# A change to a kernel

A Trainium2 kernel in raw Bass. Each change is traced through the code before it is run; then its result is given, and at the end why.

## The inputs

The reference program's inputs, by name, type and shape:

~~~text
x: float32 [8, 128, 128]
cond_1024: float32 [8, 128]
fside_Bx1x1024x16_0: float32 [8, 1, 128, 16]
L0_cond_router_W: float32 [256, 8]
L0_cond_router_bias: float32 [8]
L0_cond_w1: float32 [128, 256]
L0_cond_w3: float32 [128, 256]
L0_cond_w2: float32 [256, 128]
L0_cond_W1e: float32 [8, 128, 128]
L0_cond_W2e: float32 [8, 128, 128]
L0_ffn_router_w: float32 [8, 128]
L0_ffn_w1: float32 [128, 1536]
L0_ffn_w2: float32 [1536, 128]
L1_cond_W_z: float32 [128, 128]
L1_cond_U_z: float32 [128, 128]
L1_cond_C_z: float32 [128, 128]
L1_cond_b_z: float32 [128]
L1_cond_W_r: float32 [128, 128]
L1_cond_U_r: float32 [128, 128]
L1_cond_C_r: float32 [128, 128]
L1_cond_b_r: float32 [128]
L1_cond_W: float32 [128, 128]
L1_cond_U: float32 [128, 128]
L1_cond_C: float32 [128, 128]
L1_cond_b: float32 [128]
L1_ffn_W1: float32 [8, 128, 512]
L1_ffn_b1: float32 [8, 512]
L1_ffn_W2: float32 [8, 512, 128]
L1_ffn_b2: float32 [8, 128]
L1_ffn_gate_w: float32 [128, 8]
L1_ffn_gate_b: float32 [8]
L1_ffn_temperature: float32 []
L2_cond_W: float32 [128, 128]
L2_cond_fc_bias: float32 [128]
L2_ffn_gate_w: float32 [128, 8]
L2_ffn_gate_b: float32 [8]
L2_ffn_w1: float32 [8, 128, 512]
L2_ffn_b1: float32 [8, 512]
L2_ffn_w2: float32 [8, 512, 128]
L2_ffn_b2: float32 [8, 128]
L3_cond_Wx: float32 [128, 128]
L3_cond_Wh: float32 [128, 128]
L3_cond_b: float32 [128]
L3_ffn_P_w: float32 [64, 128]
L3_ffn_U1: float32 [12, 64]
L3_ffn_U2: float32 [12, 64]
L3_ffn_U3: float32 [12, 64]
L3_ffn_W1: float32 [12, 512, 128]
L3_ffn_W2: float32 [12, 128, 512]
L3_ffn_b2: float32 [12, 128]
~~~

## The kernel

This version passes the check below. Parts that the changes do not touch are left out, as marked.

~~~python
from contextlib import ExitStack
import concourse.bass as bass
from concourse import mybir
F32 = mybir.dt.float32
F32R = mybir.dt.float32r
ALU = mybir.AluOpType
ACT = mybir.ActivationFunctionType
AX = mybir.AxisListType
P = 128
B, T, D = 8, 128, 128
CT = 32
CHUNKS = T // CT
N = CT * B
TILES = N // P
E = 8
E3 = 12
NR3 = 3
F = 512
Q = F // P
# ... lines 20 to 25 left out
L0_UNITS = [("C", i, 0) for i in range(6)]
for k in range(1, CHUNKS):
    for u in L0_LATE if k == CHUNKS - 1 else L0_EARLY:
        L0_UNITS += [(u[0], int(u[1]), k if u[0] == "C" else k - 1)]
L0_UNITS += [("F", i, CHUNKS - 1) for i in range(6)]
# ... lines 31 to 33 left out
GRU_SLOT = L0_UNITS.index(("F", 5, 0)) + 5
def layer_units(stream, k, first=0, last=LU):
    return [(stream, i, k) for i in range(first, last)]
UNITS = L0_UNITS[:-HOLD] + layer_units("A", 0) + L0_UNITS[-HOLD:]
UNITS += layer_units("B", 0, 0, LU - HOLD)
for k in range(1, CHUNKS):
    UNITS += layer_units("A", k) + layer_units("B", k - 1, LU - HOLD)
    UNITS += layer_units("B", k, 0, LU - HOLD if k < CHUNKS - 1 else LU)
SLOTS = len(UNITS) + 2
AT = {u: n for n, u in enumerate(UNITS)}
A_START = AT["A", 0, 0]
C3 = AT["A", 0, CHUNKS - 1]
# ... lines 46 to 53 stand in the diff
def fills_y(u):
    return u[0] in "CF" and u[:2] != ("C", 0) or u[0] in "AB" and u[1] % 2 == 1
DOWNS = [n for n, u in enumerate(UNITS) if fills_y(u)]
def gru_steps(n):
    if n >= A_START:
        return [n - A_START + CT] if n - A_START < (CHUNKS - 1) * CT else []
    return []
def beat(n, quarter):
    g = 4 * (n - GRU_SLOT) + quarter
    if not GRU_SLOT <= n < A_START or g // 3 >= CT or g % 3 == 2:
# ... lines 64 to 72 left out
    stream, i, k = unit(n)
    return [("logits0", k)] if (stream, i) == ("A", 0) else [("logits1", k)] if (stream, i) == ("B", 0) else []
def x_mid(n):
    names = [(name, unit(n - lag)[2]) for name, lag, place in (
        ("c", 4, ("C", 5)), ("f", 4, ("F", 5)), ("logits", 5, ("C", 5)), ("sum0", 3, ("A", LU - 1)),
# ... lines 78 to 87 left out
X += [("sum1", CHUNKS - 1)]
M_PRO, M_L3 = 2, 3
Y_L3 = 2 * E3 // 4
def m_of(*name):
    return M_PRO + X.index(name)
# ... lines 93 to 95 left out
def routed(l, k):
    return 2 * k + l + 1 + ((l, k) == (1, CHUNKS - 1))
def at(start, n):
    return slice(start, start + n)
def made_by_act(n):
    return sum(stream in "FAB" or stream == "C" and i > 1 for stream, i, c in UNITS[:n + 1])
class OwnOrder:
    def __init__(self, engine, sem):
        self.engine, self.sem, self.n = engine, sem, 0
    def __call__(self, instruction):
        instruction.then_inc(self.sem, 1)
        self.n += 1
        self.engine.wait_ge(self.sem, self.n)
def adaln_ffn_program(nc, a, out):
    with ExitStack() as ctx:
        def sb(name, shape, dtype=F32, scope=ctx):
            return scope.enter_context(nc.sbuf_tensor(name, shape, dtype))
        def parts(name, shape):
            return sb(name + "_hi", shape, F32R), sb(name + "_lo", shape, F32R)
        def psum(name):
            return ctx.enter_context(nc.psum_tensor(name, [P, 512], F32))
        def sem(name):
            return ctx.enter_context(nc.semaphore(name))
# ... lines 119 to 145 left out
        xT = h3[:, B:]
# ... lines 147 to 152 left out
        c0 = (l2_in, sb("c0_odd", [P, N]))
        l1_x, l2_x = parts("l1_x", [P, N]), parts("l2_x", [P, N])
        gated = sb("gated", [P, 4, 512])
        acc_a = sb("acc_a", [P, TILES, D])
        acc_b = sb("acc_b", [P, TILES, D])
        zr_s = sb("zr_s", [P, 2, B])
        rh = sb("rh", [P, B])
        zh = sb("zh", [P, B])
        keep = sb("keep", [P, B])
        cand = sb("cand", [P, B])
        fresh = sb("fresh", [P, B])
        NG = TILES * NR3 * E3
# ... lines 165 to 170 stand in the diff
        with ExitStack() as layers:
            with ExitStack() as raw:
                l2_up_raw = sb("l2_up_raw", [P, E, F], scope=raw)
            l2_up_lo = sb("l2_up_lo", [P, E, F], F32R, scope=layers)
            l2_dn = sb("l2_dn", [P, E, Q, D], scope=layers)
        scaled = [sb("scaled_hi", [P, E3, N], F32R), None]
        hid3 = [sb("hid3_hi", [P, 2, 512], F32R), None]
        scaled[1] = sb("scaled_lo", [P, E3, N], F32R)
        hid3[1] = sb("hid3_lo", [P, 2, 512], F32R)
        with ExitStack() as layers:
            with ExitStack() as raw:
                l1_up_raw = sb("l1_up_raw", [P, E, F], scope=raw)
            l1_up_lo = sb("l1_up_lo", [P, E, F], F32R, scope=layers)
            l1_up_hi = sb("l1_up_hi", [P, E, F], F32R, scope=layers)
            l1_dn = sb("l1_dn", [P, E, Q, D], scope=layers)
        with ExitStack() as raw:
            w2_raw = sb("w2_raw", [P, E3, D // 32, Q, 32], scope=raw)
            l3_dn_turned = sb("l3_dn_turned", [P, E3, Q, D], scope=raw)
# ... lines 189 to 203 stand in the diff
            pair_bias = sb("pair_bias", [40, 4 * D], scope=early)
            cond_pair = sb("cond_pair", [40, D], scope=early)
            l0f_rw_in = sb("l0f_rw_in", [E, D], scope=early)
            b1_in = sb("b1_in", [2 * E * Q, P], scope=early)
            l2_w_in = sb("l2_w_in", [P, P], scope=early)
            l3_p_in = sb("l3_p_in", [DA, D], scope=early)
        l2_up_hi = sb("l2_up_hi", [P, E, F], F32R)
        l3_bc = sb("l3_bc", [P, E3, N])
# ... lines 212 to 245 left out
        dw1 = nc.dram_tensor("dw1", (CHUNKS, E3, N), F32, kind="Internal").ap()
        U = [psum("U0"), psum("U1")]
        Y = [psum("Y0"), psum("Y1")]
# ... lines 249 to 251 left out
        ident_made, consts = sem("ident_made"), sem("consts")
        ld_first, ld_l0f = sem("ld_first"), sem("ld_l0f")
        ld_x, ld_small, ld_l0, ld_late = sem("ld_x"), sem("ld_small"), sem("ld_l0"), sem("ld_late")
        ld_w13, ld_bias, third_ready = sem("ld_w13"), sem("ld_bias"), sem("third_ready")
        ld_l1, ld_l2, ld_w1, ld_w2 = sem("ld_l1"), sem("ld_l2"), sem("ld_w1"), [sem(f"ld_w2_{third}") for third in range(E3 // 4)]
        u_full = sem("u_full")
        x_turned, x_first, x_rest = sem("x_turned"), sem("x_first"), sem("x_rest")
        y_full, y_free = sem("y_full"), sem("y_free")
        m_full, m_free = sem("m_full"), sem("m_free")
# ... lines 261 to 266 stand in the diff
        l1_split, z_scaled, pre_full, l2_gelu = sem("l1_split"), sem("z_scaled"), sem("pre_full"), sem("l2_gelu")
        up_hi, up_split = sem("up_hi"), (sem("l1_up_split"), sem("l2_up_split"))
        pair_ready, gru_scaled = sem("pair_ready"), sem("gru_scaled")
        w1_turned, w1_hi, w1_split, w2_hi = sem("w1_turned"), sem("w1_hi"), sem("w1_split"), sem("w2_hi")
        w2_turned, w2_split = sem("w2_turned"), sem("w2_split")
        zeros, scaled_odd = sem("zeros"), sem("scaled_odd")
        soft_gap, soft_tanh, comb_ready = sem("soft_gap"), sem("soft_tanh"), sem("comb_ready")
        combT_ready = sem("combT_ready")
        dw_stored, dw_loaded, weighted_full = sem("dw_stored"), sem("dw_loaded"), sem("weighted_full")
        scaled_hi, scaled_all = sem("scaled_hi"), sem("scaled_all")
        l3_hid_hi, l3_hid_all = sem("l3_hid_hi"), sem("l3_hid_all")
        relu_done = sem("relu_done")
        rnn_pre, rnn_h = sem("rnn_pre"), sem("rnn_h")
        l3_consts, l3_ready, out_done = sem("l3_consts"), sem("l3_ready"), sem("out_done")
        dve_own, pool_own = sem("dve_own"), sem("pool_own")
        W13_LOADS, L0_LOADS, L0F_LOADS, L12_LOADS, W1_LOADS, W2_LOADS = 2, 3, 2, 2, 4, 4
# ... lines 283 to 315 left out
            (gate_w[:, 0, :], a["L1_ffn_gate_w"]),
            (gate_w[:, 1, :], a["L2_ffn_gate_w"]),
            (rnn_b[:, :], a["L3_cond_b"].unsqueeze(1)),
            (rnn_w[:, 0, :], a["L3_cond_Wx"]),
            (rnn_w[:, 1, :], a["L3_cond_Wh"]),
        ]
        bias_loads = [(b2[l][at(32 * b, E), :], a[f"L{l + 1}_ffn_b2"]) for l in range(2) for b in range(P // 32)]
        bias_loads += [(l3_b2[at(32 * b, E3), :], a["L3_ffn_b2"]) for b in range(P // 32)]
# ... lines 324 to 329 stand in the diff
        @block.sync
        def _(sp):
            sp.dma_start(x_in, a["x"].rearrange("b t d -> t b d")).then_inc(ld_x, 16)
            sp.dma_start(l0_w13[:, 0, :], a["L0_cond_w1"]).then_inc(ld_w13, 16)
            sp.dma_start(l0_w13[:, 1, :], a["L0_cond_w3"]).then_inc(ld_w13, 16)
            for dst, src in first_loads:
                sp.dma_start(dst, src).then_inc(ld_first, 16)
            sp.dma_start(l0_up[:, :, :], a["L0_cond_W1e"].rearrange("e c h -> c e h")).then_inc(ld_l0, 16)
            sp.dma_start(l0_w2[:, :, :], a["L0_cond_w2"].rearrange("(q p) d -> p q d", p=P)).then_inc(ld_l0, 16)
            sp.dma_start(l0_dn[:, :, :], a["L0_cond_W2e"].rearrange("e h c -> h e c")).then_inc(ld_l0, 16)
            sp.dma_start(l0f_up[:, :], a["L0_ffn_w1"]).then_inc(ld_l0f, 16)
            sp.dma_start(l0f_dn[:, :, :], a["L0_ffn_w2"].rearrange("(q p) d -> p q d", p=P)).then_inc(ld_l0f, 16)
            for dst, src in address_loads:
                sp.dma_start(dst, src).then_inc(ld_small, 16)
            sp.dma_start(l1_up_raw[:, :, :], a["L1_ffn_W1"].rearrange("e d f -> d e f")).then_inc(ld_l1, 16)
            sp.wait_ge(zeros, 4)
            for dst, src in late_loads:
                sp.dma_start(dst, src).then_inc(ld_late, 16)
# ... lines 348 to 350 left out
            for b in range(W1_LOADS):
                sp.dma_start(stage[at(b * 32, 32), :].rearrange("p (j d) -> p j d", d=32),
                             a["L3_ffn_W1"].rearrange("e (j p) d -> p (e j) d", p=32)[:, :, at(b * 32, 32)]).then_inc(ld_w1, 16)
            for dst, src in bias_loads:
                sp.dma_start(dst, src).then_inc(ld_bias, 16)
            sp.wait_ge(u_full, AT["A", LU - 1, CHUNKS - 1] + 1)
            for third in range(E3 // 4):
                for b in range(W2_LOADS):
                    sp.dma_start(w2_raw[at(b * 32, 32), at(third * 4, 4), :, :, :].rearrange("p e j q h -> p (e j) (q h)"),
                                 a["L3_ffn_W2"].rearrange("e (j o) h -> o (e j) h", o=32)
                                 [:, at(third * 16, 16), at(b * P, P)]).then_inc(ld_w2[third], 16)
            def spread_weights(c):
                sp.wait_ge(comb_ready, 2 * CHUNKS + c + (c > 0))
                for b in range(P // 32):
                    sp.dma_start(dw1[c, :, :].rearrange("e (i b t) -> e i b t", i=TILES, t=32)[:, :, b, :],
                                 turned[at(b * 32, E3), :, :]).then_inc(dw_stored, 16)
# ... lines 367 to 369 left out
                else:
                    sp.wait_ge(u_full, AT["B", 0, CHUNKS - 1] + 1)
# ... lines 372 to 374 left out
            for c in range(CHUNKS):
                if c < CHUNKS - 1:
# ... lines 377 to 382 left out
            sp.wait_ge(out_done, CHUNKS * B * 16)
        @block.gpsimd
        def _(pool):
# ... lines 386 to 407 left out
                                   base=0, pattern=[[-32, P // 32]], channel_multiplier=1))
            own(pool.affine_select(out=group_mask[:, :], in_=group_mask[:, :], compare_op=ALU.is_ge, fill=0.0,
                                   base=31, pattern=[[32, P // 32]], channel_multiplier=-1))
            rm = rank_mask[:, 0:B]
            own(pool.affine_select(out=rm, in_=rm, compare_op=ALU.is_ge, fill=0.0,
                                   base=0, pattern=[[-R, B]], channel_multiplier=1))
            pool.affine_select(out=rm, in_=rm, compare_op=ALU.is_ge, fill=0.0,
                               base=R - 1, pattern=[[R, B]], channel_multiplier=-1).then_inc(consts, 1)
# ... lines 416 to 421 stand in the diff
            own(nc.gpsimd.tensor_copy(pair_w[0:40, :], pair_bias[:, :]))
            nc.gpsimd.tensor_tensor(out=pair_w[32:40, :], in0=pair_bias[32:40, :], in1=pair_w[32:40, :],
                                    op=ALU.subtract).then_inc(pair_ready, 1)
            pool.wait_ge(pair_ready, 1)
# ... lines 426 to 438 stand in the diff
                    pool.wait_ge(gru_h, step)
                pool.wait_ge(gru_gates, 2 * step + 2)
                own(nc.gpsimd.tensor_scalar(zh[:, :], zr_s[:, 0, :], -0.5, 0.5, ALU.mult, ALU.add))
# ... lines 442 to 447 stand in the diff
            def scaled_low(c, j):
                pool.wait_ge(scaled_hi, c * (E3 // 2) + j + 1)
                if c == 0:
                    pool.wait_ge(y_full, DOWNS.index(AT["B", 2 * j + 1, CHUNKS - 1]) + 1)
                source = weighted if c else l3_weighted
                nc.gpsimd.tensor_tensor(out=scaled[1][:, 2 * j:2 * j + 2, :].rearrange("p e n -> p (e n)"),
                                        in0=source[:, j % 2, :],
                                        in1=scaled[0][:, 2 * j:2 * j + 2, :].rearrange("p e n -> p (e n)"),
                                        op=ALU.subtract).then_inc(scaled_all, 1)
            def hidden_low(c, half):
                pool.wait_ge(l3_hid_hi, 2 * c + half + 1)
                nc.gpsimd.tensor_tensor(out=hid3[1][:, half, :], in0=gated[:, half, :], in1=hid3[0][:, half, :],
                                        op=ALU.subtract).then_inc(l3_hid_all, 1)
            for j in POOL_FIRST:
                scaled_low(0, j)
            for c in range(CHUNKS - 1):
# ... lines 464 to 467 left out
            for half in range(2):
                hidden_low(CHUNKS - 1, half)
        @block.scalar
        def _(sc):
            sc.wait_ge(ident_made, 1)
            nc.scalar.activation(table[:, :], ident[:, 0:1], ACT.Tanh)
            def load_small(loads):
                for dst, src in loads:
                    sc.dma_start(dst, src).then_inc(ld_small, 16)
            sc.wait_ge(zeros, 1)
            load_small(small_loads[:9])
            def sigmoid_c():
                sc.wait_ge(m_free, M_PRO)
                nc.scalar.activation(sig_a[:, 0:T * B // P * E], score[:, 0:T * B // P * E], ACT.Sigmoid).then_inc(l0_sig, 1)
            def mid_copies(n):
                if n == MID_SLOT + 1:
                    m = bank_of("mid", 0)
                    sc.wait_ge(m_full, m_of("mid", 0) + 1)
                    nc.scalar.activation(l2_uT[:, :], m[:, 0:P], ACT.Copy)
                    nc.scalar.activation(l2_wT[:, :], m[:, P:2 * P], ACT.Copy).then_inc(m_free, 1)
                if n == MID_SLOT + 2:
                    m = bank_of("mid", 2)
                    sc.wait_ge(m_full, m_of("mid", 2) + 1)
                    sc.wait_ge(m_free, m_of("mid", 1) + 1)
                    nc.scalar.activation(b1T[:, :], m[:, 0:2 * E * Q], ACT.Copy)
                    nc.scalar.activation(l3_pT[:, :], m[:, 128:128 + DA], ACT.Copy)
                    nc.scalar.activation(l3_uT[:, :], m[0:DA, 256:256 + NR3 * E3], ACT.Copy).then_inc(m_free, 1)
            def gru_gates_of(step):
                sc.wait_ge(gru_zr, 2 * step + 1)
                nc.scalar.activation(zr_s[:, 1, :], HH[:, at(step % CT * B, B)], ACT.Tanh, scale=0.5).then_inc(gru_gates, 1)
                sc.wait_ge(gru_zr, 2 * step + 2)
                nc.scalar.activation(zr_s[:, 0, :], ZR[:, at(step % CT * B, B)], ACT.Tanh, scale=0.5).then_inc(gru_gates, 1)
            def gru_cand_of(step):
                sc.wait_ge(gru_hh, step + 1)
                nc.scalar.activation(cand[:, :], HH[:, at(N + step % CT * B, B)], ACT.Tanh).then_inc(gru_cand, 1)
            def rnn_step(step):
                sc.wait_ge(rnn_pre, step + 1)
                nc.scalar.activation(h3[:, at((step + 1) * B, B)], ZR[:, at(step % CT * B, B)], ACT.Tanh,
                                     bias=rnn_b[:, 0:1]).then_inc(rnn_h, 1)
            def hidden(n):
                stream, i, k = unit(n)
                if (stream, i) == ("C", 1) or not stream:
                    return
                sc.wait_ge(u_full, n + 1)
                if (stream, i) == ("C", 0):
                    nc.scalar.activation(act[:, :], U[n % 2][:, :], ACT.Tanh, scale=0.5).then_inc(e_full, 1)
                elif stream == "C":
                    nc.scalar.activation(gated[:, n % 4, :], U[n % 2][:, :], ACT.Gelu).then_inc(ga_full, 1)
                elif stream == "F":
# ... lines 517 to 523 left out
            def square_l0(n):
                stream, i, k = unit(n)
                if stream == "F":
                    sc.wait_ge(relu_done, k * 6 + i + 1)
                    nc.scalar.activation(gated[:, n % 4, :], relu[:, i % 2, :], ACT.Square).then_inc(ga_full, 1)
            def sigmoid_l0(n):
                if n in SIG_SLOT:
                    sc.wait_ge(m_free, m_of("logits", SIG_SLOT.index(n)) + 1)
# ... lines 532 to 534 left out
            def softmax_tanh(count, n, r=R12):
                sc.wait_ge(soft_gap, count)
                nc.scalar.activation(r[1][:, 0:n], r[5][:, 0:n], ACT.Tanh, scale=0.5).then_inc(soft_tanh, 1)
            def routing(n):
# ... lines 539 to 541 left out
                if n == L3_SCORE + 2:
                    softmax_tanh(2 * CHUNKS, TILES * NR3 * E3, R3)
            def l2_input(n):
                if unit(n - 4)[:2] == ("A", LU - 1):
                    k = unit(n - 4)[2]
                    sc.wait_ge(pre_full, k + 1)
                    nc.scalar.activation(l2_in[:, :], bank_of("zp", k)[:, 0:N], ACT.Gelu).then_inc(l2_gelu, 1)
            def up_high(n):
                for l in range(2):
                    if n not in UP_HI_SLOTS[l]:
                        continue
                    e = UP_HI_SLOTS[l].index(n)
                    if e == 0:
                        sc.wait_ge((ld_l1, ld_l2)[l], 16 * L12_LOADS)
# ... lines 556 to 561 stand in the diff
                nc.scalar.activation(scaled[0][:, 2 * j:2 * j + 2, :].rearrange("p e n -> p (e n)"), l3_weighted[:, j % 2, :],
                                     ACT.Copy).then_inc(scaled_hi, 1)
            def l3_high(n):
                if n - 1 in AHEAD:
                    scaled_first_high(AHEAD.index(n - 1))
                if n in W1_SLOTS:
                    e = W1_SLOTS.index(n)
                    sc.wait_ge(w1_turned, e + 1)
                    nc.scalar.activation(l3_up[0][:, e, :], l3_up_turned[:, e, :], ACT.Copy).then_inc(w1_hi, 1)
                if 0 <= n - 1 - W2_SLOT < E3:
                    e = n - 1 - W2_SLOT
                    sc.wait_ge(w2_turned, e + 1)
                    nc.scalar.activation(l3_dn[0][:, e, :, :], l3_dn_turned[:, e, :, :], ACT.Copy).then_inc(w2_hi, 1)
            for n in range(A_START):
                for quarter in range(4):
# ... lines 577 to 593 left out
                    if quarter == 2 and n != SIG_LATE:
                        hidden(n)
                    if quarter == 3 and n == 0:
                        load_small(small_loads[9:])
                    if quarter == 3 and n == 1:
                        sigmoid_c()
                    if quarter == 3 and n not in (SIG_LATE, SIG_SLOT[2]):
                        sigmoid_l0(n)
# ... lines 602 to 607 stand in the diff
                for step in steps:
                    gru_gates_of(step)
                    gru_cand_of(step)
                for step in rnn[:1]:
                    rnn_step(step)
                l2_input(n)
                hidden(n)
                l3_high(n - 1)
# ... lines 616 to 621 left out
            for n in range(SLOTS, AHEAD[-1] + 3):
                if n - 2 in AHEAD:
                    scaled_first_high(AHEAD.index(n - 2))
            def idle(*_):
                pass
            def scaled_high(c, j):
                sc.wait_ge(weighted_full, c * (E3 // 2) + j + 1)
                nc.scalar.activation(scaled[0][:, 2 * j:2 * j + 2, :].rearrange("p e n -> p (e n)"), weighted[:, j % 2, :],
                                     ACT.Copy).then_inc(scaled_hi, 1)
            def l3(c, step, route_next):
                for half in range(2):
                    for s in range(8):
                        step(half * 8 + s)
                    if half == 0 and route_next:
                        softmax_tanh(2 * CHUNKS + c + 2, TILES * NR3 * E3, R3)
                    sc.wait_ge(u_full, U0_L3 + c * 2 + half + 1)
                    sc.wait_ge(y_full, Y0_L3 + c * Y_L3)
                    nc.scalar.activation(gated[:, half, :], U[half][:, :], ACT.Gelu).then_inc(l3_hid, 1)
                    sc.wait_ge(l3_hid, 2 * c + half + 1)
                    nc.scalar.activation(hid3[0][:, half, :], gated[:, half, :], ACT.Copy).then_inc(l3_hid_hi, 1)
# ... lines 642 to 652 left out
            l3(CHUNKS - 1, idle, False)
        @block.vector
        def _(dve):
# ... lines 656 to 659 left out
            def ts(out, in0, s1, op0, s2=None, op1=None):
                if op1 is None:
                    return v.tensor_scalar(out, in0, s1, None, op0)
                return v.tensor_scalar(out, in0, s1, s2, op0, op1)
            def stt(out, in0, scalar, in1, op0, op1):
                return v.scalar_tensor_tensor(out=out, in0=in0, scalar=scalar, in1=in1, op0=op0, op1=op1)
# ... lines 666 to 671 left out
            def rank_compare(scores, g, n, room, parts=range(3)):
# ... lines 673 to 677 left out
                if 0 in parts:
                    own(tt(ca, other, mine, ALU.is_gt))
                if 1 in parts:
                    own(tt(cb, other, mine, ALU.is_equal))
                if 2 in parts:
                    own(tt(cb, cb, earlier[:, :, :].unsqueeze(1).to_broadcast([P, g, n, n]), ALU.mult))
            def rank_mask_top(g, n, k, room, r=R12, parts=range(2)):
# ... lines 685 to 694 left out
            def softmax_gaps(g, n, r=R12):
                score, sig_a, sig_b, rank, mask, gap, top, den = r
                own(v.tensor_reduce(out=top[:, 0:g], in_=grp(score, g, n), axis=AX.X, op=ALU.max))
                tt(grp(gap, g, n), grp(score, g, n), over(top, g, n), ALU.subtract).then_inc(soft_gap, 1)
# ... lines 699 to 720 left out
            def gru_reset(step):
# ... lines 722 to 725 left out
                stt(rh[:, :], zr_s[:, 1, :], 1.0, h, ALU.add, ALU.mult).then_inc(gru_rh, 1)
            def gru_update(step):
# ... lines 728 to 730 left out
                stt(h_of(step), fresh[:, :], 0.5, keep[:, :], ALU.mult, ALU.add).then_inc(gru_h, 1)
            def split_l1(step):
# ... lines 733 to 737 left out
                src = h_gru[:, at(step // CT % 2 * N + half * (N // 2), N // 2)]
                cols = at(half * (N // 2), N // 2)
                own(v.tensor_copy(l1_x[0][:, cols], src))
                tt(l1_x[1][:, cols], src, l1_x[0][:, cols], ALU.subtract).then_inc(l1_split, 1)
# ... lines 742 to 744 left out
            for i in range(2):
                dve.wait_ge(x_turned, i + 1)
                x_part(i, at(0, CT)).then_inc(x_first, 1)
            for i in range(2):
                x_part(i, at(CT, T - CT)).then_inc(x_rest, 1)
# ... lines 750 to 754 left out
            v.tensor_copy(l0f_rw[:, :], M[0][:, 64:64 + E]).then_inc(m_free, 1)
# ... lines 756 to 760 left out
            def scores_c():
                dve.wait_ge(m_full, M_PRO)
                own(v.tensor_copy(okay[:, :], M[1][:, SX:SX + E]))
                tt(grp(score, GX, E), grp(M[1], GX, E), okay[:, :].unsqueeze(1).to_broadcast([P, GX, E]), ALU.add).then_inc(m_free, 1)
            def route_c(tiles, parts):
                g = len(tiles)
                cols, den_c, okay_c = at(tiles[0] * E, g * E), den[:, at(tiles[0], g)], okay[:, at(tiles[0], g)]
# ... lines 768 to 778 left out
                if 3 in parts:
# ... lines 780 to 782 left out
                    own(ts(den_c, den_c, 1e-9, ALU.add))
                if 4 in parts:
                    own(v.reciprocal(den_c, den_c))
                    own(tt(den_c, den_c, okay_c, ALU.mult))
                    own(tt(grp(comb_c, g, E), grp(comb_c, g, E), over(den_c, g, E), ALU.mult))
                if 5 in parts:
                    own(ts(okay_c, okay_c, -0.5, ALU.mult, 0.5, ALU.add))
                    own(tt(grp(mask_c, g, E), grp(mask_c, g, E), over(okay_c, g, E), ALU.mult))
                    own(tt(comb_c, comb_c, mask_c, ALU.add))
            def add_expert(j, pieces, part, acc, comb, first=False):
# ... lines 793 to 795 left out
                src = Y[j % 2][:, col:col + D]
                weight = comb[:, row, e:e + 1] if any(comb is t for t in mix_l) else comb[:, row * E + e:row * E + e + 1]
                if first and part < TILES:
                    ins = ts(acc[:, i, :], src, weight, ALU.mult)
                else:
                    ins = stt(acc[:, i, :], src, weight, acc[:, i, :], ALU.mult, ALU.add)
# ... lines 802 to 804 left out
                elif part % TILES == TILES - 1:
# ... lines 806 to 810 left out
            def f_router_weights(k, parts=range(3)):
                comb_b = comb_f[k % 2]
                if 0 in parts:
                    own(tt(comb_b[:, :], sig_a[:, 0:S], mask[:, 0:S], ALU.mult))
                    own(v.tensor_reduce(out=den[:, 0:TILES], in_=grp(comb_b, TILES, E), axis=AX.X, op=ALU.add))
                if 1 in parts:
                    own(ts(den[:, 0:TILES], den[:, 0:TILES], 1e-20, ALU.add))
                    own(v.reciprocal(den[:, 0:TILES], den[:, 0:TILES]))
                if 2 in parts:
                    own(tt(grp(comb_b, TILES, E), grp(comb_b, TILES, E), over(den, TILES, E), ALU.mult))
            PAIR = [((i * 2 + e2) * D, e2, i) for e2 in range(2) for i in range(TILES)]
            def finish(n):
                stream, i, k = unit(n)
                if (stream, i) == ("C", 0):
                    dve.wait_ge(e_full, k + 1)
                    stt(silu[:, :], act[:, :], 1.0, U[n % 2][:, :], ALU.add, ALU.mult).then_inc(silu_done, 1)
                if (stream, i) == ("C", 1):
                    dve.wait_ge(u_full, n + 1)
                    dve.wait_ge(silu_done, k + 1)
                    stt(gated[:, n % 4, :], silu[:, :], 0.5, U[n % 2][:, :], ALU.mult, ALU.mult).then_inc(gd_full, 1)
            def add_l0(n, part):
# ... lines 832 to 834 left out
                j = DOWNS.index(n)
                if (stream, i) == ("C", 1):
# ... lines 837 to 840 left out
                elif stream == "C":
                    experts = [(c, t, k * TILES + t, 2 * (i - 2) + e2) for c, e2, t in PAIR]
                    add_expert(j, experts, part, acc_a, comb_x)
                elif i < 2:
                    add_expert(j, [(c, t, t, 2 * i + e2) for c, e2, t in PAIR], part, acc_b, comb_f[k % 2], i == 0)
                elif part < TILES:
                    add_expert(j, [(t * D, t, t, 2 + i) for t in range(TILES)], part, acc_b, comb_f[k % 2])
            def taken(*name):
                dve.wait_ge(m_full, m_of(*name) + 1)
                return bank_of(*name)
            def later_set_up():
                m = taken("mid", 1)
                dve.wait_ge(m_free, m_of("mid", 0) + 1)
                tt(pair_bias[:, 0:3 * D], pair_bias[:, 0:3 * D], m[0:40, 0:3 * D], ALU.add).then_inc(m_free, 1)
            def take_sums(n):
                if n == MID_SLOT + 1:
                    later_set_up()
                stream, i, k = unit(n - 4)
# ... lines 859 to 865 stand in the diff
                if (stream, i) == ("C", 5):
                    v.tensor_copy(score[:, 0:S], taken("logits", k)[:, 0:S]).then_inc(m_free, 1)
            def up_low(n):
                if n - 1 in UP_HI_SLOTS[1]:
                    e = UP_HI_SLOTS[1].index(n - 1)
                    dve.wait_ge(up_hi, E + e + 1)
                    tt(l2_up_lo[:, e, :], l2_up_raw[:, e, :], l2_up_hi[:, e, :], ALU.subtract).then_inc(up_split[1], 1)
            def turn_w1(n):
                if n in W1_SLOTS:
                    e = W1_SLOTS.index(n)
                    if e == 0:
                        dve.wait_ge(ld_w1, 16 * W1_LOADS)
                    v.transpose(l3_up_turned[:, e, :].rearrange("p (q b f) -> p b q f", q=Q, f=32),
                                stage[:, at(e * F, F)].rearrange("p (b q f) -> p b q f", q=Q, f=32)).then_inc(w1_turned, 1)
                if n - 2 in W1_SLOTS:
                    e = W1_SLOTS.index(n - 2)
                    dve.wait_ge(w1_hi, e + 1)
                    tt(l3_up[1][:, e, :], l3_up_turned[:, e, :], l3_up[0][:, e, :], ALU.subtract).then_inc(w1_split, 1)
            def w2_low(e):
                dve.wait_ge(w2_hi, e + 1)
                tt(l3_dn[1][:, e, :, :], l3_dn_turned[:, e, :, :], l3_dn[0][:, e, :, :], ALU.subtract).then_inc(w2_split, 1)
# ... lines 887 to 895 left out
            def route_f_quarter(n, quarter):
                for k, slot in enumerate(SIG_SLOT):
# ... lines 898 to 902 left out
                    if place in (3, 4):
                        rank_mask_top(TILES, E, 2, (cmp_a, cmp_b), parts=(place - 3,))
                    if place in (5, 6, 7):
                        f_router_weights(k, (place - 5,))
            def add_layer(n):
                stream, i, k = unit(n)
                if stream and stream in "AB" and i % 2 == 1:
                    j, e = DOWNS.index(n), i // 2
# ... lines 911 to 915 left out
            def routing_scores(l, k):
                bank = taken(f"logits{l}", k)
                tt(grp(score, TILES, E), grp(bank, TILES, E),
                   bc[:, (1 + l) * E:(2 + l) * E].unsqueeze(1).to_broadcast([P, TILES, E]), ALU.add).then_inc(m_free, 1)
                dve.wait_ge(m_free, m_of(f"logits{l}", k) + 1)
                if l == 0:
                    own(ts(score[:, 0:S], score[:, 0:S], inv_temp[:, 0:1], ALU.mult))
                softmax_gaps(TILES, E)
            def layer_sums(n):
                stream, i, k = unit(n - 3)
                if (stream, i) == ("A", LU - 1):
                    x = x1[:, at(k * N, N)]
                    tt(x, x, taken("sum0", k)[:, 0:N], ALU.add).then_inc(m_free, 1)
                    tt(z1m[:, :].rearrange("p (t b) -> p t b", b=B), taken("zp", k)[:, N:].rearrange("p (t b) -> p t b", b=B),
                       rank_mask[:, 0:B].unsqueeze(1).to_broadcast([P, CT, B]), ALU.mult).then_inc(z_scaled, 1)
                if (stream, i) == ("B", LU - 1):
                    tt(x3[:, at(k * N, N)], x1[:, at(k * N, N)], taken("sum1", k)[:, 0:N], ALU.add).then_inc(m_free, 1)
                stream, i, k = unit(n - 4)
                if (stream, i) == ("A", LU - 1):
                    dve.wait_ge(l2_gelu, k + 1)
                    own(v.tensor_copy(l2_x[0][:, :], l2_in[:, :]))
                    tt(l2_x[1][:, :], l2_in[:, :], l2_x[0][:, :], ALU.subtract).then_inc(m_free, 1)
# ... lines 938 to 960 left out
            def l3_gather(c):
                dve.wait_ge(rnn_h, (c + 1) * CT)
                v.tensor_copy(l3_in.rearrange("p (b t) -> p b t", b=B),
                              h3[:, at(c * N + B, N)].rearrange("p (t b) -> p b t", b=B)).then_inc(l3_ready, 1)
            def l3_residual(c):
                v.tensor_copy(x3_c.rearrange("p (b t) -> p b t", b=B),
                              x3[:, at(c * N, N)].rearrange("p (t b) -> p b t", b=B)).then_inc(l3_ready, 1)
            def l3_address(idx, bank):
                dve.wait_ge(m_full, idx + 1)
                v.tensor_copy(addr, bank[0:DA, 0:N]).then_inc(m_free, 1)
            GR = TILES * NR3
            def l3_scores(idx, bank):
                dve.wait_ge(m_full, idx + 1)
                v.tensor_copy(R3[0][:, :], bank[:, 0:GR * E3]).then_inc(m_free, 1)
                dve.wait_ge(m_free, idx + 1)
# ... lines 976 to 980 left out
            def l3_weights(c):
                dve.wait_ge(comb_ready, 2 * CHUNKS + c + (c > 0))
# ... lines 983 to 992 left out
            def l3_scale_first(j):
# ... lines 994 to 997 left out
                tt(l3_weighted[:, j % 2, :].rearrange("p (e n) -> p e n", e=2), bc_of(j),
                   l3_in.unsqueeze(1).to_broadcast([P, 2, N]), ALU.mult).then_inc(weighted_full, 1)
            def l3_low_first(j):
                dve.wait_ge(scaled_hi, j + 1)
                dve.wait_ge(y_full, DOWNS.index(AT["B", 2 * j + 1, CHUNKS - 1]) + 1)
                tt(scaled[1][:, 2 * j:2 * j + 2, :].rearrange("p e n -> p (e n)"), l3_weighted[:, j % 2, :],
                   scaled[0][:, 2 * j:2 * j + 2, :].rearrange("p e n -> p (e n)"), ALU.subtract).then_inc(scaled_odd, 1)
# ... lines 1005 to 1073 left out
            def l3_scale(c, j):
# ... lines 1075 to 1078 left out
                tt(weighted[:, j % 2, :].rearrange("p (e n) -> p e n", e=2), bc_of(j),
                   l3_in.unsqueeze(1).to_broadcast([P, 2, N]), ALU.mult).then_inc(weighted_full, 1)
# ... lines 1081 to 1084 left out
            def l3(c, route_next):
# ... lines 1086 to 1101 left out
                v.tensor_copy(acc_a[:, :, :], by_tile(M[0])).then_inc(m_free, 1)
                dve.wait_ge(m_free, sums + 1)
# ... lines 1104 to 1127 left out
        def _(pe):
            def mm(out, lhsT, rhs, start=True, stop=True, shared=False):
                return nc.tensor.matmul(out, lhsT, rhs, start=start, stop=stop, skip_group_check=shared)
            def mm3(out, lhsT, rhs, first, last):
                mm(out, lhsT[0], rhs[0], first, False)
                mm(out, lhsT[1], rhs[0], False, False)
                return mm(out, lhsT[0], rhs[1], False, last)
            def tiles(t):
                return [t[:, i * P:(i + 1) * P] for i in range(TILES)]
            def wait_m(idx):
                pe.wait_ge(m_free, idx - 1)
# ... lines 1139 to 1153 left out
            def router_c():
# ... lines 1155 to 1160 left out
                pe.wait_ge(x_rest, 2)
                for i in range(T * B // P):
                    mm(M[1][:, i * E:(i + 1) * E], xT[:, i * P:(i + 1) * P], l0_rw[:, 0, :])
# ... lines 1164 to 1181 left out
            def gru_inputs(chunk):
                for g, bank in ((0, ZR[:, 0:N]), (1, HH[:, 0:N]), (2, HH[:, N:2 * N])):
                    mm(bank, pair_w[:, g * D:(g + 1) * D], sel_pair[:, :], g != 2, False, True)
                    mm(bank, gru_w[:, g, :], x1[:, at(chunk * N, N)], False, False, True)
            def gru_gates_of(step):
# ... lines 1187 to 1192 left out
                if step % CT == 0:
                    pe.wait_ge(m_free, m_of("f", step // CT) + 1)
                    gru_inputs(step // CT)
                h = h_gru[:, at((step - 1) % (2 * CT) * B, B)]
                for g in (1, 0):
                    mm((ZR, HH)[g][:, at(step % CT * B, B)], gru_u[:, g, :], h, False, False, True).then_inc(gru_zr, 1)
            def gru_cand_of(step):
                pe.wait_ge(gru_rh, step + 1)
                mm(HH[:, at(N + step % CT * B, B)], gru_u[:, 2, :], rh[:, :], False, False, True).then_inc(gru_hh, 1)
            def rnn_inputs(c):
                if c:
                    pe.wait_ge(rnn_h, c * CT)
                mm(ZR[:, 0:N], rnn_w[:, 0, :], x3[:, at(c * N, N)], True, False, True)
            def rnn_step(step):
                if step:
                    pe.wait_ge(rnn_h, step)
                mm(ZR[:, at(step % CT * B, B)], rnn_w[:, 1, :], h3[:, at(step * B, B)], False, False, True).then_inc(rnn_pre, 1)
            def wait_hidden(n):
                stream, i, k = unit(n)
                if (stream, i) == ("C", 0):
                    pe.wait_ge(silu_done, k + 1)
                elif (stream, i) == ("C", 1):
# ... lines 1215 to 1217 left out
            def project(n, halves=(0, 1)):
                stream, i, k = unit(n)
                if not stream:
                    return
                if 0 in halves:
                    project_waits(n)
                for h in halves:
                    u = U[n % 2][:, h * N:(h + 1) * N]
                    if stream in "AB":
# ... lines 1227 to 1234 stand in the diff
                if 1 in halves:
                    last.then_inc(u_full, 1)
            def project_waits(n):
                stream, i, k = unit(n)
                if n == 0:
                    pe.wait_ge(ld_w13, 16 * W13_LOADS)
                    pe.wait_ge(x_first, 2)
                if n == 2:
# ... lines 1243 to 1250 stand in the diff
                    pe.wait_ge(m_free, m_of("zp", k) + 1)
                if stream in "AB" and k == 0 and i % 2 == 0:
                    pe.wait_ge(up_split[stream == "B"], i // 2 + 1)
                if n >= 2:
                    wait_hidden(n - 2)
            def down_layer(n):
                stream, i, k = unit(n)
                e, t, last_half = i // 2, i % 2, n + (i % 2 == 0)
                j = DOWNS.index(last_half)
# ... lines 1260 to 1264 left out
                for q in range(Q):
                    hid = gated[:, (last_half - 1 + q // 2) % 4, at((q % 2) * N + t * P, P)]
# ... lines 1267 to 1269 left out
            def down(n, halves=(0, 1)):
                stream, i, k = unit(n)
                if not stream or (stream, i) == ("C", 0):
# ... lines 1273 to 1276 left out
                j = DOWNS.index(n)
                if j == 0 and 0 in halves:
                    pe.wait_ge(x_rest, 2)
# ... lines 1280 to 1284 left out
                for t in halves:
                    for h in range(2):
                        hid = gated[:, n % 4, h * N + t * P:h * N + (t + 1) * P]
                        if stream == "C" and i == 1:
                            last = mm(y[:, t * D:(t + 1) * D], hid, l0_w2[:, h, :], h == 0, h == 1)
                        elif stream == "C":
                            last = mm(y[:, (2 * t + h) * D:(2 * t + h + 1) * D], hid, l0_dn[:, 2 * (i - 2) + h, :])
                        elif i < 2:
# ... lines 1293 to 1297 left out
            def logits(n):
# ... lines 1299 to 1301 left out
                if stream == "A":
                    pe.wait_ge(gru_h, (k + 1) * CT)
                    m, x = bank("logits0", k), h_gru[:, at(k % 2 * N, N)]
                else:
                    pe.wait_ge(m_free, m_of("zp", k) + 1)
                    m, x = bank("logits1", k), l2_in
                for t, xt in enumerate(tiles(x)):
                    last = mm(m[:, t * E:(t + 1) * E], xt, gate_w[:, int(stream == "B"), :])
                last.then_inc(m_full, 1)
            def sums_l0(n):
                stream, i, k = unit(n - 4)
                if (stream, i) == ("C", 5):
                    pe.wait_ge(y_free, DOWNS.index(n - 4) + 1)
                    transpose_tiles(bank("c", k), acc_a)
                if (stream, i) == ("F", 5):
                    pe.wait_ge(y_free, DOWNS.index(n - 4) + 1)
                    transpose_tiles(bank("f", k), acc_b)
                stream, i, k = unit(n - 5)
                if (stream, i) == ("C", 5):
                    pe.wait_ge(m_free, m_of("c", k) + 1)
                    m = bank("logits", k)
                    for t, x in enumerate(tiles(c0[k % 2])):
                        last = mm(m[:, t * E:(t + 1) * E], x, l0f_rw[:, :])
                    last.then_inc(m_full, 1)
            def layer_sum(n):
# ... lines 1327 to 1335 left out
                pe.wait_ge(y_free, DOWNS.index(n - 3) + 1)
# ... lines 1337 to 1344 left out
            def l2_inner(n):
                if unit(n - 3)[:2] == ("A", LU - 1):
# ... lines 1347 to 1349 left out
                    pe.wait_ge(m_free, m_of("sum0", k) + 1)
# ... lines 1351 to 1358 left out
            def l3_scores(addr_idx, idx, bank):
                wait_m(idx)
                pe.wait_ge(m_free, addr_idx + 1)
# ... lines 1362 to 1409 left out
            def l3(c, step, route_next):
                m0, y0 = M0_L3 + c * M_L3, Y0_L3 + c * Y_L3
                n = 0
                for half in range(2):
                    for h in range(2):
                        for e in range(E3):
# ... lines 1416 to 1423 left out
                            if h == 1 and e == E3 - 1:
                                last.then_inc(u_full, 1)
# ... lines 1426 to 1487 left out
~~~

## The check

Each version is built for the chip and then run in the instruction-level simulator with its race detector on. The run must end, and the outputs must be finite and agree with the reference within bounds. A version can fail by a data race, a semaphore race, a deadlock, NaN or inf, wrong values, a read of memory that it has not written, or a refusal by the build. The simulator fills memory that was never written with NaN and refuses most reads of bytes that still belong to an earlier tile. The race detector takes semaphore waits and drains, with what follows from them, as order. Queue order serves between TensorE's matmuls and transposes, except in the row-tile case below; on another engine it does not order a compute instruction's write after an earlier compute instruction's read, whatever the distance. It also counts as data races, when nothing orders them, two engines on one PSUM bank and 32-partition quadrant, reads included; two matmuls from different row tiles of one tiling mode into one bank and quadrant; and two Pool instructions in which different Q7 cores both read or both write the same 16 partitions, the cores being counted from each operand's start partition. A wait on an engine's compute instruction covers its earlier compute instructions. Most reads of SBUF or PSUM bytes last written under another tensor's name are refused, padding included.

## Change 1, to the kernel above

~~~diff
--- before.py
+++ after.py
@@ -46,8 +46,12 @@
 SIG_SLOT = [AT["C", 5, k] + 5 for k in range(CHUNKS)]
 SIG_SLOT[2] = AT["C", 5, CHUNKS - 1] + 1
 SIG_LATE = SIG_SLOT[1]
+L0_SPLIT_X = CHUNKS - 2
+L0_LAST_RAW = [AT["C", 1, 1], AT["C", 3, 1], AT["F", 1, 0], AT["F", 3, 0], AT["F", 5, 0], AT["C", 5, 1]]
+L0_HI_SLOTS = [3, 4, 10, 11, 12, 5]
+L0_HI_ORDER = sorted(range(6), key=lambda j: L0_HI_SLOTS[j])
 GELU_AGAIN = AT["F", 5, 1], A_START - 2
-UP_HI_SLOTS = [8, 9] + [14 + e for e in range(E - 2)], [A_START + 4 + 2 * e for e in range(E)]
+UP_HI_SLOTS = [10, 12] + [14 + e for e in range(E - 2)], [A_START + 4 + 2 * e for e in range(E)]
 W1_SLOTS = [AT[stream, i, k] for k in (1, 2) for stream, i in zip("AAABBB", (7, 9, 11, 7, 9, 11))]
 def unit(n):
     return UNITS[n] if 0 <= n < len(UNITS) else ("", 0, 0)
@@ -165,6 +169,12 @@
         l3_cmp_a = sb("l3_cmp_a", [P, NG * E3])
         with ExitStack() as raw:
             stage = sb("stage", [P, E3 * F], scope=raw)
+            with ExitStack() as first:
+                l0_w13_hi = sb("l0_w13_hi", [P, 2, 2 * P], F32R, scope=first)
+                l0_up_hi = sb("l0_up_hi", [P, E, P], F32R, scope=first)
+                l0f_up_hi = sb("l0f_up_hi", [P, 12 * P], F32R, scope=first)
+                l0_x = [sb(f"l0_x{i}", [P, 2, N], F32R, scope=first) for i in range(2)]
+                l0f_x = [sb(f"l0f_x{i}", [P, 2, N], F32R, scope=first) for i in range(2)]
             l3_up_turned = sb("l3_up_turned", [P, E3, F], scope=raw)
         l3_up_hi = sb("l3_up_hi", [P, E3, F], F32R)
         l3_up = (l3_up_hi, sb("l3_up_lo", [P, E3, F], F32R))
@@ -189,15 +199,20 @@
         l3_dn_hi = sb("l3_dn_hi", [P, E3, Q, D], F32R)
         l3_dn = (l3_dn_hi, sb("l3_dn_lo", [P, E3, Q, D], F32R))
         with ExitStack() as early:
-            l0_up = sb("l0_up", [P, E, P], scope=early)
+            with ExitStack() as raw:
+                l0_up = sb("l0_up", [P, E, P], scope=raw)
+                l0_w13 = sb("l0_w13", [P, 2, 2 * P], scope=raw)
+            l0_up_lo = sb("l0_up_lo", [P, E, P], F32R, scope=early)
+            l0_w13_lo = sb("l0_w13_lo", [P, 2, 2 * P], F32R, scope=early)
             l0_dn = sb("l0_dn", [P, E, D], scope=early)
-            l0_w13 = sb("l0_w13", [P, 2, 2 * P], scope=early)
             l0_w2 = sb("l0_w2", [P, 2, D], scope=early)
             silu = sb("silu", [P, 512], scope=early)
             act = sb("act", [P, 512], scope=early)
             gru_c = sb("gru_c", [P, 3 * D], scope=early)
             relu = sb("relu", [P, 2, 512], scope=early)
-            l0f_up = sb("l0f_up", [P, 12 * P], scope=early)
+            with ExitStack() as raw:
+                l0f_up = sb("l0f_up", [P, 12 * P], scope=raw)
+            l0f_up_lo = sb("l0f_up_lo", [P, 12 * P], F32R, scope=early)
             l0f_dn = sb("l0f_dn", [P, 12, D], scope=early)
             gru_w = sb("gru_w", [P, 3, D], scope=early)
             gru_u = sb("gru_u", [P, 3, D], scope=early)
@@ -261,6 +276,7 @@
         e_full, ga_full, gd_full = sem("e_full"), sem("ga_full"), sem("gd_full")
         l3_hid = sem("l3_hid")
         set_up = sem("set_up")
+        l0_hi, l0_lo, l0_x_split, l0f_x_split = sem("l0_hi"), sem("l0_lo"), sem("l0_x_split"), sem("l0f_x_split")
         l0_sig, silu_done = sem("l0_sig"), sem("silu_done")
         gru_zr, gru_gates, gru_rh = sem("gru_zr"), sem("gru_gates"), sem("gru_rh")
         gru_hh, gru_cand, gru_h, gru_keep = sem("gru_hh"), sem("gru_cand"), sem("gru_h"), sem("gru_keep")
@@ -324,6 +340,14 @@
         FIRST, SMALL, LATE = len(first_loads), len(small_loads) + len(address_loads), len(late_loads)
         def low_of(j):
             return (scaled_all, POOL_FIRST.index(j) + 1) if j in POOL_FIRST else (scaled_odd, (j - 1) // 2)
+        def l0_weights(tiles, j):
+            w13, w_up, f_up = tiles
+            if j == 0:
+                return w13[:, :, :].rearrange("p i n -> p (i n)")
+            if j in (1, 5):
+                return w_up[:, at(4 * (j == 5), 4), :].rearrange("p e h -> p (e h)")
+            return f_up[:, at(512 * (j - 2), 512)]
+        l0_raw, l0_high, l0_low = (l0_w13, l0_up, l0f_up), (l0_w13_hi, l0_up_hi, l0f_up_hi), (l0_w13_lo, l0_up_lo, l0f_up_lo)
         def bank_of(*name):
             return M[m_of(*name) % 2]
         block = ctx.enter_context(nc.Block())
@@ -416,6 +440,17 @@
             for t, n in ((earlier8, E), (earlier12, E3)):
                 pool.affine_select(out=t[:, :, :], in_=t[:, :, :], compare_op=ALU.is_gt, fill=0.0,
                                    base=0, pattern=[[1, n], [-1, n]], channel_multiplier=0).then_inc(consts, 1)
+            pool.wait_ge(x_rest, 2)
+            for i in range(2):
+                src = xT[:, at((L0_SPLIT_X + i) * N, N)]
+                own(nc.gpsimd.tensor_copy(l0_x[i][:, 0, :], src))
+                nc.gpsimd.tensor_tensor(out=l0_x[i][:, 1, :], in0=src, in1=l0_x[i][:, 0, :], op=ALU.subtract).then_inc(l0_x_split, 1)
+            def l0_low_part(j):
+                pool.wait_ge(l0_hi, L0_HI_ORDER.index(j) + 1)
+                pool.wait_ge(u_full, L0_LAST_RAW[j] + 1)
+                nc.gpsimd.tensor_tensor(out=l0_weights(l0_low, j), in0=l0_weights(l0_raw, j), in1=l0_weights(l0_high, j),
+                                        op=ALU.subtract).then_inc(l0_lo, 1)
+            l0_low_part(0)
             pool.wait_ge(m_free, m_of("mid", 1) + 1)
             pool.wait_ge(zeros, 5)
             own(nc.gpsimd.tensor_tensor(out=pair_bias[:, 3 * D:], in0=pair_bias[:, 3 * D:], in1=cond_pair[:, :], op=ALU.add))
@@ -426,13 +461,21 @@
             pool.wait_ge(ld_late, 16 * LATE)
             nc.gpsimd.tensor_scalar(gru_u[:, 2, :], gru_u[:, 2, :], 0.5, None, ALU.mult).then_inc(gru_scaled, 1)
             pool.wait_ge(gru_scaled, 1)
-            for e in range(E):
+            def l1_low_part(e):
                 pool.wait_ge(up_hi, e + 1)
                 if e:
                     pool.wait_ge(up_split[0], e)
                 nc.gpsimd.tensor_tensor(out=l1_up_lo[:, e, :], in0=l1_up_raw[:, e, :], in1=l1_up_hi[:, e, :],
                                         op=ALU.subtract).then_inc(up_split[0], 1)
-            pool.wait_ge(up_split[0], E)
+            l0_low_part(1)
+            l1_low_part(0)
+            l0_low_part(2)
+            l1_low_part(1)
+            l0_low_part(3)
+            l0_low_part(4)
+            l1_low_part(2)
+            l0_low_part(5)
+            l1_low_part(3)
             def gru_keep_of(step):
                 h = h_gru[:, at((step - 1) % (2 * CT) * B, B)]
                 if step:
@@ -442,6 +485,8 @@
                 nc.gpsimd.tensor_tensor(out=keep[:, :], in0=zh[:, :], in1=h, op=ALU.mult).then_inc(gru_keep, 1)
             for step in range(T):
                 gru_keep_of(step)
+                if step < E - 4:
+                    l1_low_part(4 + step)
             pool.wait_ge(y_full, DOWNS.index(AT["F", 5, CHUNKS - 1]) + 1)
             for t in (spread[:, :, :], third[:, :, :]):
                 pool.memset(t, 0.0).then_inc(l3_consts, 1)
@@ -556,6 +601,16 @@
                         if l == 1:
                             sc.wait_ge(y_full, DOWNS.index(AT["C", 5, CHUNKS - 1]) + 1)
                     nc.scalar.activation(up[l][0][:, e, :], (l1_up_raw, l2_up_raw)[l][:, e, :], ACT.Copy).then_inc(up_hi, 1)
+            def l0_high_part(n):
+                if n in L0_HI_SLOTS:
+                    j = L0_HI_SLOTS.index(n)
+                    if j == 0:
+                        sc.wait_ge(ld_w13, 16 * W13_LOADS)
+                    if j == 1:
+                        sc.wait_ge(ld_l0, 16 * L0_LOADS)
+                    if j == 2:
+                        sc.wait_ge(ld_l0f, 16 * L0F_LOADS)
+                    nc.scalar.activation(l0_weights(l0_high, j), l0_weights(l0_raw, j), ACT.Copy).then_inc(l0_hi, 1)
             def scaled_first_high(j):
                 sc.wait_ge(weighted_full, j + 1)
                 sc.wait_ge(u_full, AT["B", 2 * j + 1, CHUNKS - 1] + 1)
@@ -602,6 +657,7 @@
                     if quarter == 3 and n != SIG_LATE:
                         square_l0(n)
                     if quarter == 3:
+                        l0_high_part(n)
                         up_high(n)
             for n in range(A_START, SLOTS):
                 steps, rnn = gru_steps(n), rnn_steps(n)
@@ -859,7 +915,12 @@
                 if (stream, i, k) == ("C", 5, 0):
                     dve.wait_ge(m_free, m_of("mid", 2) + 1)
                 if (stream, i) == ("C", 5):
-                    ts(c0[k % 2][:, :], taken("c", k)[:, 0:N], 1.0 / 3.0, ALU.mult).then_inc(m_free, 1)
+                    m = taken("c", k)[:, 0:N]
+                    if k:
+                        parts = l0f_x[k % 2]
+                        own(ts(parts[:, 0, :], m, 1.0 / 3.0, ALU.mult))
+                        stt(parts[:, 1, :], m, 1.0 / 3.0, parts[:, 0, :], ALU.mult, ALU.subtract).then_inc(l0f_x_split, 1)
+                    ts(c0[k % 2][:, :], m, 1.0 / 3.0, ALU.mult).then_inc(m_free, 1)
                 if (stream, i) == ("F", 5):
                     tt(x1[:, at(k * N, N)], xT[:, at(k * N, N)], taken("f", k)[:, 0:N], ALU.add).then_inc(m_free, 1)
                 stream, i, k = unit(n - 5)
@@ -1227,8 +1288,15 @@
                         cols = at((2 * i + h) % Q * P, P)
                         last = mm3(u, [w[:, i // 2, cols] for w in up[stream == "B"]],
                                    [x[:, :] for x in (l1_x, l2_x)[stream == "B"]], True, True)
+                    elif stream == "F" and k:
+                        cols = at((2 * i + h) * P, P)
+                        last = mm3(u, [w[:, cols] for w in (l0f_up_hi, l0f_up_lo)], [l0f_x[k % 2][:, side, :] for side in range(2)], True, True)
                     elif stream == "F":
                         last = mm(u, l0f_up[:, at((2 * i + h) * P, P)], c0[k % 2][:, :])
+                    elif k >= L0_SPLIT_X:
+                        w = [t[:, i, h * P:(h + 1) * P] for t in (l0_w13_hi, l0_w13_lo)] if i < 2 else \
+                            [t[:, 2 * (i - 2) + h, :] for t in (l0_up_hi, l0_up_lo)]
+                        last = mm3(u, w, [l0_x[k - L0_SPLIT_X][:, side, :] for side in range(2)], True, True)
                     else:
                         w = l0_w13[:, i, h * P:(h + 1) * P] if i < 2 else l0_up[:, 2 * (i - 2) + h, :]
                         last = mm(u, w, xT[:, k * N:(k + 1) * N])
@@ -1243,8 +1311,16 @@
                     pe.wait_ge(ld_l0, 16 * L0_LOADS)
                 if (stream, i, k) == ("F", 0, 0):
                     pe.wait_ge(ld_l0f, 16 * L0F_LOADS)
-                if (stream, i) == ("F", 0):
+                if (stream, i, k) == ("F", 0, 0):
                     pe.wait_ge(m_free, m_of("c", k) + 1)
+                if (stream, i) == ("F", 0) and k:
+                    pe.wait_ge(l0f_x_split, k)
+                if stream == "F" and k == 1 and i % 2 == 0:
+                    pe.wait_ge(l0_lo, 3 + i // 2)
+                if (stream, i) == ("C", 0) and k >= L0_SPLIT_X:
+                    pe.wait_ge(l0_x_split, k - L0_SPLIT_X + 1)
+                if stream == "C" and k == L0_SPLIT_X and i in (0, 2, 4):
+                    pe.wait_ge(l0_lo, (1, 2, 6)[i // 2])
                 if (stream, i) == ("A", 0):
                     pe.wait_ge(l1_split, 2 * (k + 1))
                 if (stream, i) == ("B", 0):
~~~

### Trace

1. Hunks in order:
- Slot lists: `L0_SPLIT_X = 2`, `L0_LAST_RAW`, `L0_HI_SLOTS`, `L0_HI_ORDER`; `UP_HI_SLOTS[0]` starts 10, 12 instead of 8, 9.
- Seven F32R tensors in scope `first`, before `l3_up_turned`.
- `l0_up`, `l0_w13`, `l0f_up` become raw, with `_lo` tensors laid over them.
- Four semaphores, and the `l0_weights` helper.
- Pool: x split, `l0_low_part`, `l1_low_part` interleaved with the GRU; `wait_ge(up_split[0], E)` removed.
- ACT: `l0_high_part`.
- DVE: `l0f_x` parts beside `c0`.
- PE: `mm3` for C with k >= 2 and F with k >= 1; new waits; the `m_free` wait of `("F", 0)` kept only for k = 0.

2. Space. `first` holds 2 + 4 + 6 + 4 + 4 = 20 KiB per partition. `l3_up_turned` takes 12*512*4 = 24 KiB from the same start after `first` closes, so the peak does not grow. In `early`, `l0_up` + `l0_w13` = 6 KiB are replaced by `_lo` tensors of the same sizes at the same offsets, and `l0f_up_lo` equals `l0f_up`. The total is unchanged, and `l2_up_hi` (16 KiB) still covers the same set: 4 + 2 + 4 + 2 + 2 + 2.

3. Does `turn_w1` overwrite the `first` tensors too early? Its first write is at `("A", 7, 1)`. Last PE reads are C,5,3 and F,5,3, all ahead of the A,0 units whose `y_full` DVE has consumed by then. Pool's reads of the high parts precede `l0_lo`, on which PE waited, and ACT's writes precede `l0_hi`. `l2_up_hi` is written after `y_full` of C,5,3, whose matmuls follow the last read of `l0_up_lo` on PE. Ordered.

4. Counts of `l0_hi`. Slots [3, 4, 10, 11, 12, 5] give the order 0, 1, 5, 2, 3, 4. `L0_HI_ORDER.index(j) + 1` is 1, 2, 4, 5, 6, 3 for j = 0..5. ACT issues one part per slot in that order, each incrementing by one. Loads: `ld_w13` at j 0, `ld_l0` at j 1 (j 5 comes one slot later, covered), `ld_l0f` at j 2. Correct.

5. Counts of `l0_lo`. Pool calls parts 0, 1, 2, 3, 4, 5 in that order. PE waits 1 for C,0,2 (w13), 2 for C,2,2 (experts 0-3), 6 for C,4,2 (experts 4-7), and 3, 4, 5 for F,0,1, F,2,1, F,4,1. F unit i uses columns of (2i+h)*128, so part 2 serves i = 0, 1, part 3 serves 2, 3 and part 4 serves 4, 5. Every wait matches the part it needs.

6. Is raw data overwritten while PE still reads it? Part 0 waits `u_full` >= AT[C,1,1]+1; raw w13 is last used at k = 1. Part 1 waits for C,3,1, part 5 for C,5,1, and parts 2-4 for F,1,0, F,3,0 and F,5,0. From k = 1 F uses the split. `u_full` sits on the last matmul, and TensorE completes in order by the Trainium skill's "TensorE: Matmul & The Clock Gate". Are raw bytes read under a wrong name? Part 5 touches only experts 4-7, untouched by part 1. The subtraction is elementwise over identical addresses. Closed.

7. x split. Pool waits `x_rest` 2; chunks 2 and 3 are columns 512-1023, inside the rest range, which starts at CT*B = 256. The high copy goes through `own`, so the subtraction reads finished data. `l0_x_split` is 1 then 2; PE waits k-2+1, that is 1 and 2. `xT` is rewritten only by later RNN steps, behind PE.

8. `l0f_x`. For k = 1 DVE writes `l0f_x[1]` high under `own`, then low with the increment; PE waits 1. k = 2 uses buffer 0 and waits 2; k = 3 reuses buffer 1 and waits 3. Does the k = 3 write meet PE reads of F,·,1? F,·,1 units lie in the k = 2 block, while `taken("c", 3)` needs `m_full` incremented by PE four slots after C,5,3. That completion covers the earlier matmuls. The `stt` has one PSUM input, which the PSUM page permits. `m_free` is still on the last read of the bank, and its increment covers the earlier reads.

9. The removed `m_free` wait for F,0,k>0. Those units no longer read `c0`; the logits matmuls still wait `m_of("c", k) + 1` themselves. Nothing else printed needs it.

10. Deadlock on Pool. `l0_low_part(0)` now sits before the `pair_bias` work and waits for ACT slot 3 and C,1,1. Users of `pair_w` begin with the GRU, after F,5,0 + 5. Part 1 waits for C,3,1; `l1_low_part(0)` for ACT slot 10; `l1_low_part(1)` for slot 12; parts 2-4 for F units of chunk 0; `l1_low_part(2)` for slot 14; part 5 for C,5,1; `l1_low_part(3)` for slot 15. None depends on a unit that waits for a later part: the first such are C,0,2 and F,0,1, in the following block of about slot 18. The exact interleave in `L0_EARLY` is left out.

11. GRU steps. `gru_keep_of(0)` follows `l1_low_part(3)`; then parts 4..7 follow steps 0..3 and need ACT slots 16..19. GRU_SLOT is F,5,0 + 5; with the k = 1 block being slots 6-17 and F needing routing from slot 10 on, this falls near 20-22. ACT has those slots behind it. `up_split[0]` still reaches 8, and PE waits at most 8 in A, chunk 0.

12. The removed `wait_ge(up_split[0], E)`. Later Pool operations touch `zh` and `keep`, not the split buffers. Each `gru_keep_of` contains an `own`, whose wait covers earlier Pool work. New Pool operands all start at partition 0, so Q7 cores keep their own 16 partitions. The shifted `pair_bias[32:40]` instruction follows an `own`, which also covers `l0_low_part(0)`.

13. Values. Three products of high and low parts drop only low*low, as A and B do. The high part is written by ACT, Pool or DVE as F32R and the remainder is taken from the stored value. Both halves of a U bank use disjoint columns with start set and each group is closed before the next, so clearing bits loses no sum.

14. Weighing. The riskiest new access is Pool writing `l0_*_lo` over raw weights, closed by `pool.wait_ge(u_full, L0_LAST_RAW[j] + 1)`. Second is the Pool chain against the GRU start, which rests on a left-out slot pattern. No fault follows from the printed lines; the forecast is that the version passes.

Verdict before the run: it passes the check (chance of passing: 79 in 100).

### Result

The version passed the check. It also gave the right result on a Trainium2 chip.

## Why change 1 passed

A near version read memory that it had not written, or went out of bounds:

~~~text
RuntimeError: Attempt to read data for sbuf tensor l0f_up_lo (id: 85) accessed memory that's potentially conflicting with
  - l2_up_hi (line 116, 
~~~

From that version to this one:

~~~diff
--- before.py
+++ after.py
@@ -203,8 +203,6 @@
                 l0_up = sb("l0_up", [P, E, P], scope=raw)
                 l0_w13 = sb("l0_w13", [P, 2, 2 * P], scope=raw)
-                l0f_up = sb("l0f_up", [P, 12 * P], scope=raw)
             l0_up_lo = sb("l0_up_lo", [P, E, P], F32R, scope=early)
             l0_w13_lo = sb("l0_w13_lo", [P, 2, 2 * P], F32R, scope=early)
-            l0f_up_lo = sb("l0f_up_lo", [P, 12 * P], F32R, scope=early)
             l0_dn = sb("l0_dn", [P, E, D], scope=early)
             l0_w2 = sb("l0_w2", [P, 2, D], scope=early)
@@ -213,4 +211,7 @@
             gru_c = sb("gru_c", [P, 3 * D], scope=early)
             relu = sb("relu", [P, 2, 512], scope=early)
+            with ExitStack() as raw:
+                l0f_up = sb("l0f_up", [P, 12 * P], scope=raw)
+            l0f_up_lo = sb("l0f_up_lo", [P, 12 * P], F32R, scope=early)
             l0f_dn = sb("l0f_dn", [P, 12, D], scope=early)
             gru_w = sb("gru_w", [P, 3, D], scope=early)
~~~

The easiest place to break is a layout that puts `l0f_up_lo` under `l2_up_hi`. `UNITS` places `L0_UNITS[-HOLD:]`, the tail of the chunk-3 F units, after `layer_units("A", 0)`. `HOLD` is not printed. These units read `l0f_up_lo` through `mm3`.

ACT writes `l2_up_hi` from slot `A_START + 4`, behind the wait for its load, `ld_l2`, and `sc.wait_ge(y_full, DOWNS.index(AT["C", 5, CHUNKS - 1]) + 1)`. The `y_full` wait covers the C matmuls, not the held F units.

`l2_up_hi` takes 8*512*4 = 16 KiB from the start of `early`. In this version `l0_up_lo` 4, `l0_w13_lo` 2, `l0_dn` 4, `l0_w2` 1, `silu` 2, `act` 2, `gru_c` 1.5 and `relu` 4 come first, so `l0f_up_lo` starts at 20.5 KiB, clear of it.

The near version placed it directly behind the 6 KiB of `l0_up_lo` and `l0_w13_lo`, at 6 to 12 KiB. Experts 3 to 5 of `l2_up_hi` land there, and the read was refused: "sbuf tensor l0f_up_lo ... potentially conflicting with - l2_up_hi". The message names the pair; that the reader is a held F matmul is likely.

The rule, that most reads of bytes last written under another tensor's name are refused, comes from the check and the message. Layout prevents the clash, not a wait. The low parts that `l2_up_hi` still overlays, `l0_up_lo` and `l0_w13_lo`, are read last by C units, which that `y_full` wait does cover. `l0f_up_lo` now lies under `l3_bc` instead, which takes 12 KiB directly behind `l2_up_hi` and whose writer is not printed.

The trace in hindsight. The forecast was right, but the deciding placement was not examined: step 3 tested `l2_up_hi` only against `l0_up_lo`, never against `l0f_up_lo`.

Step 2 is false in "4 + 2 + 4 + 2 + 2 + 2": the 16 KiB are 4 + 2 + 4 + 1 + 2 + 2 plus the first 1 KiB of `gru_c`.

Step 3 is false in "all ahead of the A,0 units": F,5,3 ends `L0_UNITS` and so follows layer A of chunk 0.

Step 12 is false in "not the split buffers": `l1_low_part(4 + step)` still writes `l1_up_lo` inside the GRU loop, behind its own waits.

Steps 10 and 11 rested on the left-out `L0_EARLY` order; the pass settles that the Pool chain does not deadlock.

To carry over. When a buffer is moved or added in a reused scope, sum the offsets in bytes and compare the last reader, in the real unit order, with what the overlaying tensor's writer waits for; here held units ran after that writer.
